# A change to a kernel

A Trainium2 kernel in raw Bass. Each change is traced through the code before it is run; then its result is given, and at the end why.

## The inputs

From the reference program:

~~~python
kernel_name = 'mk_vit_tower_d1_tok_img1024_r4_948af3'
~~~

The reference program's inputs, by name, type and shape:

~~~text
x: float32 [16, 3, 96, 96]
L0_tok_W: float32 [256, 768]
L0_tok_b: float32 [256]
L0_tok_cls_token: float32 [1, 1, 256]
L0_tok_pos_enc: float32 [1, 37, 256]
L0_attn_wq: float32 [256, 256]
L0_attn_wk: float32 [256, 256]
L0_attn_wv: float32 [256, 256]
L0_attn_wo: float32 [256, 256]
L0_ffn_gate_w: float32 [8, 256]
L0_ffn_w_gate: float32 [1024, 256]
L0_ffn_w_up: float32 [1024, 256]
L0_ffn_w_down: float32 [256, 1024]
L0_ffn_A1: float32 [8, 16, 256]
L0_ffn_B1: float32 [8, 1024, 16]
L0_ffn_A3: float32 [8, 16, 256]
L0_ffn_B3: float32 [8, 1024, 16]
L0_ffn_A2: float32 [8, 16, 1024]
L0_ffn_B2: float32 [8, 256, 16]
~~~

## The kernel

This version passes the check below. Parts that the changes do not touch are left out, as marked.

~~~python
from contextlib import ExitStack
import numpy as np
import concourse.bass as bass
from concourse import mybir
ALU = mybir.AluOpType
ACT = mybir.ActivationFunctionType
AX_X = mybir.AxisListType.X
F32 = mybir.dt.float32
F32R = mybir.dt.float32r
BF16 = mybir.dt.bfloat16
P = 128
IMAGES, CHANNELS, SIDE, PATCH = 16, 3, 96, 16
D = 256
F = 1024
EXPERTS, RANK = 8, 16
GRID = SIDE // PATCH
ROWS = GRID * GRID + 1
HALVES = 2
HALF_IMAGES = IMAGES // HALVES
GROUP_IMAGES = 3
GROUPS = -(-HALF_IMAGES // GROUP_IMAGES)
GR = GROUP_IMAGES * ROWS
GRE = GR + 1
HT = HALF_IMAGES * ROWS
HP = GROUPS * GR
HPE = HP + 1
KX = CHANNELS * PATCH * PATCH // P
KD = D // P
FT = F // P
EPS = 1e-5
SCORE_SCALE = float(D) ** -0.5
LORA_SCALE = 2.0
FAR = -1e30
LEAST = 1.1754944e-38
C_ID, C_MASK = 0, P
C_COS = C_MASK + GRE
C_SIN = C_COS + ROWS
C_ORDER = C_SIN + ROWS
C_ALL = C_ORDER + EXPERTS * EXPERTS
M_QK = 0
M_A13 = M_QK + KD * 4 * P
M_GATE = M_A13 + KD * 2 * P
M_B2 = M_GATE + KD * EXPERTS
M_ALL = M_B2 + KD * P
T_UP = 0
T_B13 = T_UP + 2 * KD * P
T_A2 = T_B13 + 2 * P
T_DOWN = T_A2 + P
T_ALL = T_DOWN + KD * P
NS = HALVES * FT
UP_PAIRS_FROM = FT + 5
WARM_UP = 8
PIECES = ((0, 1, 2, 4, KX), (0, 2, 4, KX))
EARLY_IN = (1, 2, 3)
STAGES = 5
STAGE = T_ALL
def vit_block(nc, patches, embed_w, value_w, small_w, ffn_w, const, table, out):
    ctx = ExitStack()
    with ctx:
        def sb(name, shape, dt=F32, where=ctx):
            return where.enter_context(nc.sbuf_tensor(name, shape, dt))
        def pair(name, cols, where=ctx):
            return [sb(f"{name}_{part}", [P, cols], F32R, where) for part in ("hi", "lo")]
        def sem(name):
            return ctx.enter_context(nc.semaphore(name))
        def as_f32(ap):
            return ap.bitcast(F32)
        cst = sb("cst", [P, C_ALL])
# ... lines 69 to 98 left out
        mask = [sb(f"mask{h}", [P, 2, HT]) for h in range(HALVES)]
        weight = sb("weight", [P, 2, HT])
        slot_in = sb("slot_in", [P, 2, 2, HT])
        slot_inr = pair("slot_inr", 4 * HT)
        zeros = slot_inr[0][:, 0:512]
        act_ring = sb("act_ring", [P, 2, 2, HT])
        actr = [pair(f"actr{i}", 2 * HT) for i in range(2)]
        mix_ring = sb("mix_ring", [P, 2, HT])
        mixr = [pair(f"mixr{i}", HT) for i in range(2)]
# ... lines 108 to 126 left out
        bank = [ctx.enter_context(nc.psum_tensor(f"bank{i}", [P, 512], F32)) for i in range(8)]
        def part_of(parts, a, b):
            return [p[:, a:b] for p in parts]
        def embed_load(i):
            at = [k * D for k in PIECES[0][i:i + 2]]
            return (f"w{i}", embed_w[:, at[0]:at[1]], part_of(embed, *at))
        def patch_load(h, i):
            at = [k * HP for k in PIECES[h][i:i + 2]]
            return (f"x{h}_{i}", patches[:, h, at[0]:at[1]], part_of(xhalf[h], *at))
        LOADS = [load for i in range(len(PIECES[0]) - 1) for load in (embed_load(i), patch_load(0, i))]
        LOADS += [patch_load(1, 0), patch_load(1, 1)]
        half_qk = M_A13 // 2
        LOADS += [("q_w", small_w[:, 0:half_qk], part_of(small, 0, half_qk)),
                  ("k_w", small_w[:, half_qk:M_A13], part_of(small, half_qk, M_A13)),
                  ("valout", value_w, part_of(valout, 0, 2 * KD * D)), patch_load(1, 2)]
        LOADS += [("rest_w", small_w[:, M_A13:M_ALL], part_of(small, M_A13, M_ALL))]
        LOADS += [(f"ffn{t}", ffn_w[:, t, :], part_of(ffn[t], 0, T_ALL)) for t in range(FT)]
        NAMES = [name for name, *_ in LOADS]
        EARLY = len(early_at)
        def place_of(i):
            return (i, 1) if i < EARLY else (EARLY + (i - EARLY) % STAGES, (i - EARLY) // STAGES + 1)
        places = early_at + stage
        load_at = {name: (places[place_of(i)[0]][:, 0:src.shape[1]], src, parts)
                   for i, (name, src, parts) in enumerate(LOADS)}
        loaded = [sem(f"place{i}_loaded") for i in range(len(places))]
        hi_done = sem("staged_hi_done")
        lo_done = {name: sem(f"{name}_lo_done") for name in NAMES}
        s_const, s_table = sem("const_loaded"), sem("table_loaded")
        s_rows, s_ident, s_pads, s_mhalf = sem("table_summed"), sem("ident_bf_ready"), sem("pads_cleared"), sem("minus_half_ready")
        tok_mm, tok_copied, resid_ready = sem("tok_mm"), sem("tok_copied"), sem("resid_ready")
        vo_mm, vo_hi, vo_lo = sem("vo_mm"), sem("vo_hi_ready"), sem("vo_lo_ready")
        stats_ready, moments_ready, spread_ready = sem("stats_ready"), sem("moments_ready"), sem("spread_ready")
        rstd_ready, xnorm_ready, shift_ready = sem("rstd_ready"), sem("xnorm_ready"), sem("shift_ready")
        xT_mm, xT_hi, xT_lo = sem("xT_mm"), sem("xT_hi_ready"), sem("xT_lo_ready")
        qk_mm, rot_read, rot_ready = sem("qk_mm"), sem("rot_read"), [sem("queries_rotated"), sem("keys_rotated")]
        qk_hi, queries_lo, keys_lo = sem("qk_hi_ready"), sem("queries_lo_ready"), sem("keys_lo_ready")
        v_mm, v_hi, v_lo = sem("v_mm"), sem("v_hi_ready"), sem("v_lo_ready")
        s_mm, s_masked, s_negtop = sem("scores_mm"), sem("scores_masked"), sem("neg_top_ready")
        p_ready, inv_ready = sem("probs_ready"), sem("inv_total_ready")
        pT_mm, pT_hi, pT_lo, pv_mm = sem("pT_mm"), sem("pT_hi_ready"), sem("pT_lo_ready"), sem("pv_mm")
        h2_ready = sem("h2_ready")
        gate_mm, ranks_mm, logits_ready = sem("gate_mm"), sem("ranks_mm"), sem("logits_ready")
        gap_ready, tanh_ready, slots_ready = sem("gap_ready"), sem("gap_tanh_ready"), sem("slots_ready")
        chosen_ready = sem("chosen_ready")
        ranks_ready = sem("ranks_ready")
        mask_mm, mask_ready = sem("mask_mm"), sem("mask_ready")
        weight_mm, weight_ready = sem("weight_mm"), sem("weight_ready")
        slot_in_ready, slot_hi, slot_lo = sem("slot_in_ready"), sem("slot_hi_ready"), sem("slot_lo_ready")
        mask2_ready = sem("mask2_ready")
        gate1_mm, up1_mm, gate2_mm, up2_mm = sem("gate1_mm"), sem("up1_mm"), sem("gate2_mm"), sem("up2_mm")
        silu1, silu2, act1, act2 = sem("silu1_done"), sem("silu2_done"), sem("act1_done"), sem("act2_done")
        actw, act_hi, act_lo = sem("act_weighted"), sem("act_hi_ready"), sem("act_lo_ready")
        mixed, mix_hi, mix_lo = sem("mixed"), sem("mix_hi_ready"), sem("mix_lo_ready")
        down_mm, low_mm = sem("down_mm"), sem("low_mm")
        low_masked, low_ready, low_hi, low_lo = sem("low_masked"), sem("low_ready"), sem("low_hi_ready"), sem("low_lo_ready")
        y_mm, y_act, y_dve, s_out = sem("y_mm"), sem("y_act_copied"), sem("y_dve_copied"), sem("stored")
        s_chain = sem("dve_chain")
        s_warm, s_zeros = sem("table_warm"), sem("zeros_ready")
        ident = cst[:, C_ID:C_ID + P]
        def tok_psum(h, g):
            return bank[g][0:GR, 0:D] if h == 0 else bank[4 + g // 2][0:GR, (g % 2) * D:(g % 2) * D + D]
        vo_bank = bank[1]
        def up_bank(n, w):
            return bank[4 * (n % 2) * (n == 1 or n >= UP_PAIRS_FROM) + w]
        low_bank = bank[2:4]
        def y_bank(h, m):
            return bank[(4, 6)[h] + m]
        def xT_bank(n, k):
            return bank[(0, 4, 0, 6)[n] + k]
        def rope_bank(s, parity):
            return bank[(6, 2)[s] + parity]
        def v_bank(h, g):
            return bank[(0, 6)[h] + g // 2][0:GR, (g % 2) * D:(g % 2) * D + D]
        def score_bank():
            return bank[2]
        def pT_bank():
            return bank[3]
        def rank_bank(h, w):
            return bank[(4, 6)[h] + w]
        def mask_bank(s):
            return bank[6 + s]
        def weight_bank(h, s):
            return bank[(4, 6)[h] + s]
        def logit_psum(h):
            return rank_bank(h, 1)[0:GR, HT:HT + GROUPS * EXPERTS]
        def group_rows(g):
            return min(GR, HT - g * GR)
        block = ctx.enter_context(nc.Block())
        @block.sync
        def _(sp):
            for i, name in enumerate(NAMES):
                if i >= EARLY + STAGES:
                    sp.wait_ge(hi_done, i - STAGES + 1)
                    sp.wait_ge(lo_done[NAMES[i - STAGES]], 1)
                slot, src, _parts = load_at[name]
                sp.dma_start(slot, src).then_inc(loaded[place_of(i)[0]], 16)
                if name == f"x0_{len(PIECES[0]) - 2}":
                    sp.dma_start(table_sb[:], table).then_inc(s_table, 16)
                elif name == "x1_1":
                    sp.dma_start(cst[:], const).then_inc(s_const, 16)
            for h in range(HALVES):
# ... lines 228 to 233 left out
        def _(pool):
            def inv_std(n):
                for g in range(GROUPS):
                    pool.wait_ge(spread_ready, GROUPS * n + g + 1)
                    nc.gpsimd.tensor_tensor(rstd[:, n % 2, g:g + 1], spread[:, n % 2, g:g + 1], minus_half[:, 0:1],
                                            ALU.pow).then_inc(rstd_ready, 1)
            def lo_part(name):
                pool.wait_ge(hi_done, NAMES.index(name) + 1)
                slot, _src, (hi, lo) = load_at[name]
                nc.gpsimd.tensor_tensor(lo, slot, as_f32(hi), ALU.subtract).then_inc(lo_done[name], 1)
            def embed_rows():
                pool.wait_ge(s_rows, 1)
                for g in range(GROUPS):
                    pool.wait_ge(tok_copied, g + 1)
                    nc.gpsimd.tensor_tensor(resid[1][:, g, :], resid[1][:, g, :], table_sb[:, 0, :],
                                            ALU.add).then_inc(resid_ready, 1)
            def rotated(h, s):
                pool.wait_ge(rot_read, 8 * h + 4 * (s + 1))
                nc.gpsimd.tensor_tensor(rot[s][0][:], rot[s][0][:], rot[s][1][:], ALU.subtract).then_inc(rot_ready[s], 1)
                nc.gpsimd.tensor_tensor(rot[s][2][:], rot[s][2][:], rot[s][3][:], ALU.add).then_inc(rot_ready[s], 1)
            def qk_lo_part(h, s):
                for parity in range(2):
                    pool.wait_ge(qk_hi, 4 * h + 2 * s + parity + 1)
                    at = (2 * parity + s) * HPE
                    nc.gpsimd.tensor_tensor(qk[1][:, at:at + HT], rot[s][2 * parity][:],
                                            as_f32(qk[0][:, at:at + HT]), ALU.subtract).then_inc((queries_lo, keys_lo)[s], 1)
            def second_mask(h):
                pool.wait_ge(slot_in_ready, 4 * (h + 1))
                nc.gpsimd.tensor_tensor(mask[h][:, 1, :], mask[h][:, 1, :], mask[h][:, 0, :],
                                        ALU.add).then_inc(mask2_ready, 1)
            def weigh_slot(n, slot):
                pool.wait_ge(weight_ready, 2 * (n // FT + 1))
                pool.wait_ge((act1, act2)[slot], n + 1)
                at = act_ring[:, n % 2, slot, :]
                nc.gpsimd.tensor_tensor(at, at, weight[:, slot, :], ALU.mult).then_inc(actw, 1)
            def mix(n):
                for slot in range(2):
                    weigh_slot(n, slot)
                pool.wait_ge(actw, 2 * (n + 1))
                if n >= 2:
                    pool.wait_ge(mix_hi, n - 1)
                    pool.wait_ge(mix_lo, n - 1)
                nc.gpsimd.tensor_tensor(mix_ring[:, n % 2, :], act_ring[:, n % 2, 0, :],
                                        act_ring[:, n % 2, 1, :], ALU.add).then_inc(mixed, 1)
            nc.gpsimd.memset(as_f32(zeros), 0.0).then_inc(s_zeros, 1)
            nc.gpsimd.memset(minus_half[:], -0.5).then_inc(s_mhalf, 1)
            pool.wait_ge(s_mhalf, 1)
# ... lines 281 to 287 left out
            for i in range(4):
                for part in qk:
                    last = nc.gpsimd.memset(as_f32(part[:, i * HPE + HT:(i + 1) * HPE]), 0.0)
            last.then_inc(s_pads, 1)
            lo_part("x1_2")
# ... lines 293 to 304 left out
            lo_part("ffn3")
            for n in range(NS - 1):
                mix(n)
                if n == 2:
# ... lines 309 to 313 left out
                elif n == 7:
                    second_mask(1)
                if n == NS - 2:
                    weigh_slot(n + 1, 0)
        @block.scalar
        def _(act):
            act.wait_ge(s_mhalf, 1)
            nc.scalar.activation(neg_top[:], minus_half[:], ACT.Exp).then_inc(s_warm, 1)
            def hi_part(name):
                i = NAMES.index(name)
                at, count = place_of(i)
                act.wait_ge(loaded[at], 16 * count)
                if name == f"ffn{EARLY_IN[0]}":
                    for first in NAMES[:EARLY]:
                        act.wait_ge(lo_done[first], 1)
                slot, _src, (hi, _lo) = load_at[name]
                nc.scalar.activation(hi, slot, ACT.Copy).then_inc(hi_done, 1)
            def embed_copy():
                for g in range(GROUPS):
                    act.wait_ge(tok_mm, GROUPS + max(g + 1, 2))
                    nc.scalar.activation(resid[1][:, g, :], tok_psum(1, g), ACT.Copy).then_inc(tok_copied, 1)
            def normalise(n):
                act.wait_ge(shift_ready, n // 2 + 1)
                for g in range(GROUPS):
                    nc.scalar.activation(xnorm[1][:, g, :], resid[1][:, g, :], ACT.Identity, bias=shift[:, g:g + 1],
                                         scale=rstd[:, 1, g:g + 1]).then_inc(xnorm_ready, 1)
            def xT_hi_part(n):
                act.wait_ge(xT_mm, n + 1)
                for k in range(KD):
                    nc.scalar.activation(xT[n % 2][0][:, k * HPE:k * HPE + HP], xT_bank(n, k)[:, 0:HP],
                                         ACT.Copy).then_inc(xT_hi, 1)
            def v_hi_part(h):
                act.wait_ge(v_mm, h + 1)
                if h:
                    act.wait_ge(pv_mm, GROUPS * h)
                for g in range(GROUPS):
                    nc.scalar.activation(val[0][0:GR, g * D:(g + 1) * D], v_bank(h, g), ACT.Copy).then_inc(v_hi, 1)
            def qk_hi_part(h, s):
                if h and s == 0:
                    act.wait_ge(s_mm, h)
                for parity in range(2):
                    act.wait_ge(rot_ready[s], 2 * h + parity + 1)
                    at = (2 * parity + s) * HPE
                    nc.scalar.activation(qk[0][:, at:at + HT], rot[s][2 * parity][:], ACT.Copy).then_inc(qk_hi, 1)
            def exp_scores(h):
                act.wait_ge(s_negtop, h + 1)
                if h:
                    act.wait_ge(inv_ready, h)
                for g in range(GROUPS):
                    nc.scalar.activation(scores[:, g, :], scores[:, g, :], ACT.Exp, bias=neg_top[:, g:g + 1],
                                         accum_out=total[:, g:g + 1]).then_inc(p_ready, 1)
            def pT_hi_part(h):
                act.wait_ge(pT_mm, h + 1)
                if h:
                    act.wait_ge(pv_mm, GROUPS * h)
                nc.scalar.activation(probsT[0][0:GR, :], pT_bank()[0:GR, 0:HP], ACT.Copy).then_inc(pT_hi, 1)
            def ranks_copy(h):
                act.wait_ge(ranks_mm, h + 1)
                if h:
                    act.wait_ge(slot_in_ready, 4 * h)
                for w in range(2):
                    nc.scalar.activation(ranks[:, w, :], rank_bank(h, w)[:, 0:HT], ACT.Copy).then_inc(ranks_ready, 1)
            def gap_to_tanh(h):
                act.wait_ge(gap_ready, h + 1)
                nc.scalar.activation(gap_tanh[:], gap[:], ACT.Tanh, scale=0.5).then_inc(tanh_ready, 1)
            def mask_copy(h):
                act.wait_ge(mask_mm, h + 1)
                for s in range(2):
                    nc.scalar.activation(mask[h][:, s, :], mask_bank(s)[:, 0:HT], ACT.Copy,
                                         scale=LORA_SCALE).then_inc(mask_ready, 1)
            def weight_copy(h):
                act.wait_ge(weight_mm, h + 1)
                if h:
                    act.wait_ge(actw, 2 * FT)
                for s in range(2):
                    nc.scalar.activation(weight[:, s, :], weight_bank(h, s)[:, 0:HT], ACT.Copy).then_inc(weight_ready, 1)
            def slot_hi_part(h):
                if h:
                    act.wait_ge(up2_mm, FT)
                for s in range(2):
                    for w in range(2):
                        act.wait_ge(slot_in_ready, 4 * h + 2 * s + w + 1)
                        at = slice((2 * s + w) * HT, (2 * s + w + 1) * HT)
                        nc.scalar.activation(slot_inr[0][:, at], slot_in[:, s, w, :], ACT.Copy).then_inc(slot_hi, 1)
            def silu(n, slot):
                if slot == 0:
                    act.wait_ge(gate1_mm, n + 1)
                    if n >= 2:
                        act.wait_ge(mixed, n - 1)
                        act.wait_ge(act_lo, n - 1)
                else:
                    act.wait_ge(gate2_mm, n + 1)
                nc.scalar.activation(act_ring[:, n % 2, slot, :], up_bank(n, 0)[:, 0:HT],
                                     ACT.Silu).then_inc((silu1, silu2)[slot], 1)
            def hi_parts(n):
                act.wait_ge(actw, 2 * (n + 1))
                if n >= 2:
                    act.wait_ge(down_mm, n - 1)
                nc.scalar.activation(actr[n % 2][0][:], act_ring[:, n % 2, :, :].rearrange("p s t -> p (s t)"),
                                     ACT.Copy).then_inc(act_hi, 1)
                act.wait_ge(mixed, n + 1)
                nc.scalar.activation(mixr[n % 2][0][:], mix_ring[:, n % 2, :], ACT.Copy).then_inc(mix_hi, 1)
            def low_hi_part(h):
                act.wait_ge(low_ready, h + 1)
                nc.scalar.activation(lowr[0][:], low_sum, ACT.Copy).then_inc(low_hi, 1)
            def y_copy(h):
                act.wait_ge(y_mm, KD * h + 1)
                nc.scalar.activation(yT[:, 0, :], y_bank(h, 0)[:, 0:HT], ACT.Copy).then_inc(y_act, 1)
            for name in NAMES[:NAMES.index("x1_0")]:
                hi_part(name)
            hi_part("x1_0")
            hi_part("x1_1")
            hi_part("q_w")
            hi_part("k_w")
            xT_hi_part(0)
            hi_part("valout")
            hi_part("x1_2")
            hi_part("rest_w")
            act.wait_ge(s_pads, 1)
            qk_hi_part(0, 0)
            act.wait_ge(vo_mm, 1)
            nc.scalar.activation(vo[0][:], vo_bank[:, :], ACT.Copy).then_inc(vo_hi, 1)
            qk_hi_part(0, 1)
            hi_part("ffn0")
            embed_copy()
            exp_scores(0)
            v_hi_part(0)
            pT_hi_part(0)
            normalise(1)
            hi_part("ffn1")
            xT_hi_part(1)
            hi_part("ffn2")
            hi_part("ffn3")
            xT_hi_part(2)
            hi_part("ffn4")
            qk_hi_part(1, 0)
            hi_part("ffn5")
            ranks_copy(0)
            qk_hi_part(1, 1)
            mask_copy(0)
            slot_hi_part(0)
            gap_to_tanh(0)
            hi_part("ffn6")
            exp_scores(1)
            weight_copy(0)
            for n in range(NS + 1):
                if n == FT:
                    slot_hi_part(1)
                if n < NS:
                    silu(n, 0)
                if n >= 1:
# ... lines 465 to 467 left out
                if n == 0:
                    v_hi_part(1)
                if n < NS:
                    silu(n, 1)
                if n == 0:
# ... lines 473 to 489 left out
        def _(dve):
            chain = [0]
            def link(ins):
                chain[0] += 1
                ins.then_inc(s_chain, 1)
                dve.wait_ge(s_chain, chain[0])
            def lo_part(name):
                dve.wait_ge(hi_done, NAMES.index(name) + 1)
                slot, _src, (hi, lo) = load_at[name]
                nc.vector.tensor_tensor(lo, slot, as_f32(hi), ALU.subtract).then_inc(lo_done[name], 1)
            def moments_behind(h, n, g, written):
                if 1 <= g <= GROUPS:
                    dve.wait_ge(written, GROUPS * h + g)
                    nc.vector.bn_stats(stats[:, n % 2, g - 1, :], resid[h][:, g - 1, :]).then_inc(stats_ready, 1)
                if g >= 2:
                    dve.wait_ge(stats_ready, GROUPS * n + g - 1)
                    if n >= 2:
                        dve.wait_ge(xnorm_ready, GROUPS * (n - 1))
                    nc.vector.bn_aggr(moments[:, n % 2, g - 2, :], stats[:, n % 2, g - 2, :]).then_inc(moments_ready, 1)
                    dve.wait_ge(moments_ready, GROUPS * n + g - 1)
                    nc.vector.tensor_scalar(spread[:, n % 2, g - 2:g - 1], moments[:, n % 2, g - 2, 1:2], EPS, None,
                                            ALU.add).then_inc(spread_ready, 1)
            def shift_of(n):
                dve.wait_ge(rstd_ready, GROUPS * (n + 1))
                nc.vector.scalar_tensor_tensor(out=shift[:], in0=moments[:, n % 2, :, 0], scalar=-1.0,
                                               in1=rstd[:, n % 2, :], op0=ALU.mult, op1=ALU.mult).then_inc(shift_ready, 1)
            def normalise(h, n):
                if n >= 2:
                    dve.wait_ge(xT_mm, n - 1)
                for g in range(GROUPS):
                    dve.wait_ge(rstd_ready, GROUPS * n + g + 1)
                    nc.vector.tensor_scalar(xnorm[n % 2][:, g, :], resid[h][:, g, :], moments[:, n % 2, g, 0:1],
                                            rstd[:, n % 2, g:g + 1], ALU.subtract, ALU.mult).then_inc(xnorm_ready, 1)
            def embed_rows(h):
                for g in range(GROUPS + 2):
                    if g < GROUPS and h == 0:
                        dve.wait_ge(tok_mm, g + 1)
                        nc.vector.tensor_tensor(resid[0][:, g, :], tok_psum(0, g), table_sb[:, 0, :],
                                                ALU.add).then_inc(resid_ready, 1)
                    moments_behind(h, h, g, resid_ready)
            def xT_lo_part(n):
                for k in range(KD):
                    dve.wait_ge(xT_hi, KD * n + k + 1)
                    at = slice(k * HPE, k * HPE + HP)
                    nc.vector.tensor_tensor(xT[n % 2][1][:, at], xT_bank(n, k)[:, 0:HP],
                                            as_f32(xT[n % 2][0][:, at]), ALU.subtract).then_inc(xT_lo, 1)
            def rotate(h, s, parities=(0, 1)):
                if h:
                    dve.wait_ge((queries_lo, keys_lo)[s], 2 * h)
                for i, parity, at in ((0, 0, C_COS), (2, 0, C_SIN), (1, 1, C_SIN), (3, 1, C_COS)):
                    if parity not in parities:
                        continue
                    dve.wait_ge(qk_mm, 4 * h + 2 * s + parity + 1)
                    factor = cst[:, at:at + ROWS].unsqueeze(1).to_broadcast([P, HALF_IMAGES, ROWS])
                    nc.vector.tensor_tensor(rot[s][i][:].rearrange("p (b t) -> p b t", t=ROWS),
                                            rope_bank(s, parity)[:, 0:HT].rearrange("p (b t) -> p b t", t=ROWS),
                                            factor, ALU.mult).then_inc(rot_read, 1)
            def rotated_keys(h):
                dve.wait_ge(rot_read, 8 * (h + 1))
                nc.vector.tensor_tensor(rot[1][0][:], rot[1][0][:], rot[1][1][:], ALU.subtract).then_inc(rot_ready[1], 1)
                nc.vector.tensor_tensor(rot[1][2][:], rot[1][2][:], rot[1][3][:], ALU.add).then_inc(rot_ready[1], 1)
            def keys_lo_part():
                for parity in range(2):
                    dve.wait_ge(qk_hi, 3 + parity)
                    at = (2 * parity + 1) * HPE
                    nc.vector.tensor_tensor(qk[1][:, at:at + HT], rot[1][2 * parity][:],
                                            as_f32(qk[0][:, at:at + HT]), ALU.subtract).then_inc(keys_lo, 1)
            def v_lo_part(h):
                for g in range(GROUPS):
                    dve.wait_ge(v_hi, GROUPS * h + max(g + 1, 2))
                    at = slice(g * D, (g + 1) * D)
                    nc.vector.tensor_tensor(val[1][0:GR, at], v_bank(h, g), as_f32(val[0][0:GR, at]),
                                            ALU.subtract).then_inc(v_lo, 1)
            def mask_scores(h):
                dve.wait_ge(s_mm, h + 1)
                if h:
                    dve.wait_ge(pT_mm, h)
                nc.vector.scalar_tensor_tensor(
                    out=scores[:], in0=score_bank()[0:GR, 0:GROUPS * GRE].rearrange("p (g t) -> p g t", t=GRE),
                    scalar=SCORE_SCALE, in1=cst[0:GR, C_MASK:C_MASK + GRE].unsqueeze(1).to_broadcast([GR, GROUPS, GRE]),
                    op0=ALU.mult, op1=ALU.add).then_inc(s_masked, 1)
                dve.wait_ge(s_masked, h + 1)
                dve.wait_ge(s_warm, 1)
                nc.vector.tensor_reduce(neg_top[:], scores[:], AX_X, ALU.max, negate=True).then_inc(s_negtop, 1)
            def inv_sums(h):
                dve.wait_ge(p_ready, GROUPS * (h + 1))
                if h:
                    dve.wait_ge(h2_ready, GROUPS * h)
                nc.vector.reciprocal(inv_total[:], total[:]).then_inc(inv_ready, 1)
            def pT_lo_part(h):
                dve.wait_ge(pT_hi, h + 1)
                nc.vector.tensor_tensor(probsT[1][0:GR, :], pT_bank()[0:GR, 0:HP], as_f32(probsT[0][0:GR, :]),
                                        ALU.subtract).then_inc(pT_lo, 1)
            def add_attention(h, steps=range(GROUPS + 2)):
                dve.wait_ge(inv_ready, h + 1)
                for g in steps:
                    if g < GROUPS:
                        dve.wait_ge(pv_mm, GROUPS * h + max(g + 1, 2))
                        nc.vector.scalar_tensor_tensor(out=resid[h][:, g, :], in0=v_bank(h, g),
                                                       scalar=inv_total[:, g:g + 1], in1=resid[h][:, g, :],
                                                       op0=ALU.mult, op1=ALU.add).then_inc(h2_ready, 1)
                    moments_behind(h, 2 + h, g, h2_ready)
            def choose(h):
# ... lines 593 to 598 left out
                link(nc.vector.tensor_tensor(versus[:], logits[:].unsqueeze(2).to_broadcast(all_pairs),
                                             logits[:].unsqueeze(3).to_broadcast(all_pairs), ALU.subtract))
                order = cst[0:GR, C_ORDER:C_ORDER + EXPERTS * EXPERTS]
                link(nc.vector.tensor_tensor(versus[:].rearrange("p g e j -> p g (e j)"),
                                             versus[:].rearrange("p g e j -> p g (e j)"),
                                             order.unsqueeze(1).to_broadcast([GR, GROUPS, EXPERTS * EXPERTS]), ALU.is_ge))
                link(nc.vector.tensor_reduce(place[:], versus[:], AX_X, ALU.add))
                if h:
                    dve.wait_ge(mask_mm, h)
                places = place[:].unsqueeze(3).to_broadcast([GR, GROUPS, EXPERTS, RANK])
                nc.vector.tensor_scalar(chosen_x[:, 0], places, 0.0, None, ALU.is_equal).then_inc(chosen_ready, 1)
                dve.wait_ge(chosen_ready, 2 * h + 1)
                nc.vector.scalar_tensor_tensor(out=chosen_x[:, 1], in0=places, scalar=1.0, in1=chosen_x[:, 0],
                                               op0=ALU.is_equal, op1=ALU.subtract).then_inc(chosen_ready, 1)
                link(nc.vector.scalar_tensor_tensor(out=second[:], in0=place[:], scalar=1.0, in1=logits[:],
                                                    op0=ALU.is_equal, op1=ALU.mult))
                link(nc.vector.tensor_reduce(best[:, 1, :], second[:], AX_X, ALU.add))
                if h:
                    dve.wait_ge(tanh_ready, h)
                nc.vector.tensor_tensor(gap[:], best[:, 0, :], best[:, 1, :], ALU.subtract).then_inc(gap_ready, 1)
            def weigh(h):
                dve.wait_ge(tanh_ready, h + 1)
                for s, sign in enumerate((0.5, -0.5)):
                    nc.vector.tensor_scalar(slot_w[:, s, :], gap_tanh[:], sign, 0.5, ALU.mult, ALU.add).then_inc(s_chain, 1)
                chain[0] += 2
                dve.wait_ge(s_chain, chain[0])
                if h:
                    dve.wait_ge(weight_mm, h)
                nc.vector.tensor_copy(slot_wx[:], slot_w[:].unsqueeze(3).to_broadcast([GR, 2, GROUPS, P])).then_inc(slots_ready, 1)
            def slot_inputs(h, s):
                dve.wait_ge(mask_ready, 2 * h + s + 1)
                for w in range(2):
                    dve.wait_ge(ranks_ready, 2 * h + w + 1)
                    nc.vector.tensor_tensor(slot_in[:, s, w, :], ranks[:, w, :], mask[h][:, s, :],
                                            ALU.mult).then_inc(slot_in_ready, 1)
            def slot_lo_part(h, s):
                for w in range(2):
                    dve.wait_ge(slot_hi, 4 * h + 2 * s + w + 1)
                    at = slice((2 * s + w) * HT, (2 * s + w + 1) * HT)
                    nc.vector.tensor_tensor(slot_inr[1][:, at], slot_in[:, s, w, :], as_f32(slot_inr[0][:, at]),
                                            ALU.subtract).then_inc(slot_lo, 1)
            def gated(n, slot):
                if slot == 0:
                    dve.wait_ge(silu1, n + 1)
                    dve.wait_ge(up1_mm, n + 1)
                else:
                    dve.wait_ge(silu2, n + 1)
                    dve.wait_ge(up2_mm, n + 1)
                at = act_ring[:, n % 2, slot, :]
                nc.vector.tensor_tensor(at, up_bank(n, 1)[:, 0:HT], at, ALU.mult).then_inc((act1, act2)[slot], 1)
            def lo_parts(n):
                if n >= 2:
                    dve.wait_ge(down_mm, n - 1)
                dve.wait_ge(act_hi, n + 1)
                nc.vector.tensor_tensor(actr[n % 2][1][:], act_ring[:, n % 2, :, :].rearrange("p s t -> p (s t)"),
                                        as_f32(actr[n % 2][0][:]), ALU.subtract).then_inc(act_lo, 1)
                dve.wait_ge(mix_hi, n + 1)
                nc.vector.tensor_tensor(mixr[n % 2][1][:], mix_ring[:, n % 2, :], as_f32(mixr[n % 2][0][:]),
                                        ALU.subtract).then_inc(mix_lo, 1)
            def last_mix():
                n = NS - 1
                dve.wait_ge(act2, n + 1)
                at = act_ring[:, n % 2, :, :]
                nc.vector.tensor_tensor(at[:, 1, :], at[:, 1, :], weight[:, 1, :], ALU.mult).then_inc(actw, 1)
                dve.wait_ge(actw, 2 * (n + 1))
                nc.vector.tensor_tensor(mix_ring[:, n % 2, :], at[:, 0, :], at[:, 1, :], ALU.add).then_inc(mixed, 1)
            def low_sums(h):
                dve.wait_ge(slot_lo, 4 * HALVES)
                dve.wait_ge(mask2_ready, h + 1)
                if h:
                    dve.wait_ge(s_out, 16 * KD * h)
                for s in range(2):
                    dve.wait_ge(low_mm, 2 * h + s + 1)
                    nc.vector.tensor_tensor(low[:, s, :], low_bank[s][:, 0:HT], mask[h][:, s, :],
                                            ALU.mult).then_inc(low_masked, 1)
                dve.wait_ge(low_masked, 2 * (h + 1))
                if h:
                    dve.wait_ge(low_lo, h)
                nc.vector.tensor_tensor(low_sum, low[:, 0, :], low[:, 1, :], ALU.add).then_inc(low_ready, 1)
            def low_lo_part(h):
                dve.wait_ge(low_hi, h + 1)
                nc.vector.tensor_tensor(lowr[1][:], low_sum, as_f32(lowr[0][:]), ALU.subtract).then_inc(low_lo, 1)
            def y_copy(h):
                dve.wait_ge(y_mm, KD * (h + 1))
                nc.vector.tensor_copy(yT[:, 1, :], y_bank(h, 1)[:, 0:HT]).then_inc(y_dve, 1)
            for i in range(len(PIECES[0]) - 1):
                lo_part(f"x0_{i}")
            dve.wait_ge(s_table, 16)
            nc.vector.tensor_tensor(table_sb[:, 0, :], table_sb[:, 0, :], table_sb[:, 1, :], ALU.add).then_inc(s_rows, 1)
            dve.wait_ge(s_rows, 1)
            embed_rows(0)
            normalise(0, 0)
            lo_part("x1_1")
            xT_lo_part(0)
            lo_part("valout")
            rotate(0, 0)
            rotate(0, 1)
            rotated_keys(0)
            keys_lo_part()
            dve.wait_ge(vo_hi, 1)
            nc.vector.tensor_tensor(vo[1][:], vo_bank[:, :], as_f32(vo[0][:]), ALU.subtract).then_inc(vo_lo, 1)
            lo_part("ffn0")
            mask_scores(0)
            embed_rows(1)
            v_lo_part(0)
            inv_sums(0)
            pT_lo_part(0)
            shift_of(1)
            add_attention(0, range(GROUPS))
            xT_lo_part(1)
            add_attention(0, range(GROUPS, GROUPS + 2))
            dve.wait_ge(s_const, 16)
            nc.vector.tensor_copy(ident_bf[:], ident).then_inc(s_ident, 1)
            normalise(0, 2)
# ... lines 713 to 723 left out
            lo_part("ffn5")
            for n in range(NS + 1):
                if n == FT:
                    slot_lo_part(1, 0)
                    slot_lo_part(1, 1)
                if n < NS:
                    gated(n, 0)
                if n >= 1:
                    lo_parts(n - 1)
                if n == 0:
                    v_lo_part(1)
                if n < NS:
                    gated(n, 1)
                if n == NS - 1:
                    last_mix()
                if n == 0:
# ... lines 740 to 763 left out
        def _(pe):
            def product(dst, w, x, start, stop, open_bank=False):
                nc.tensor.matmul(dst, w[0], x[0], start=start, stop=False, skip_group_check=open_bank)
                nc.tensor.matmul(dst, w[0], x[1], start=False, stop=False, skip_group_check=open_bank)
                return nc.tensor.matmul(dst, w[1], x[0], start=False, stop=stop, skip_group_check=open_bank)
            def cols(parts, a, b, rows=P):
                return [p[0:rows, a:b] for p in parts]
            def split(name):
                pe.wait_ge(hi_done, NAMES.index(name) + 1)
                pe.wait_ge(lo_done[name], 1)
# ... lines 774 to 788 left out
            def value_out():
                split("valout")
                pe.wait_ge(xT_lo, KD)
                for m in range(KD):
                    for k in range(KD):
                        last = product(vo_bank[:, m * D:(m + 1) * D], cols(valout, k * D + m * P, k * D + (m + 1) * P),
                                       cols(valout, (KD + k) * D, (KD + k + 1) * D), k == 0, k == KD - 1)
                last.then_inc(vo_mm, 1)
            def transpose_rows(n):
                pe.wait_ge(s_const, 16)
                pe.wait_ge(resid_ready, GROUPS * HALVES if n else GROUPS)
                if n == 2:
                    pe.wait_ge(h2_ready, GROUPS)
# ... lines 802 to 809 left out
            def queries_keys(h, s):
# ... lines 811 to 814 left out
                elif s == 0:
                    pe.wait_ge(rot_read, 4)
                else:
                    pe.wait_ge(s_masked, 1)
                    pe.wait_ge(pT_lo, 1)
# ... lines 820 to 825 left out
            def values(h):
                pe.wait_ge(vo_lo, 1)
                if h == 0:
                    pe.wait_ge(xT_lo, KD)
                else:
                    pe.wait_ge(mask_ready, 2)
                for g in range(GROUPS):
                    for k in range(KD):
                        at = k * HPE + g * GR
                        last = product(v_bank(h, g), cols(xT[h], at, at + GR), cols(vo, k * D, (k + 1) * D),
                                       k == 0, k == KD - 1)
                last.then_inc(v_mm, 1)
            def score(h):
# ... lines 839 to 841 left out
                if h == 0:
                    pe.wait_ge(rot_read, 8)
                else:
                    pe.wait_ge(rot_read, 16)
                for g in range(GROUPS):
# ... lines 847 to 851 left out
            def transpose_probs(h):
                pe.wait_ge(p_ready, GROUPS * (h + 1))
                for g in range(GROUPS):
                    last = nc.tensor.transpose(pT_bank()[0:GR, g * GR:(g + 1) * GR], scores[:, g, 0:GR],
                                               ident[0:GR, 0:GR])
                last.then_inc(pT_mm, 1)
            def weighted_values(h):
                pe.wait_ge(pT_lo, h + 1)
                for g in range(GROUPS):
                    pe.wait_ge(v_lo, GROUPS * h + max(g + 1, 2))
                    last = product(v_bank(h, g), cols(probsT, g * GR, (g + 1) * GR, GR),
                                   cols(val, g * D, (g + 1) * D, GR), True, True)
                    last.then_inc(pv_mm, 1)
            def router(h):
                split("rest_w")
                pe.wait_ge(xT_lo, KD * (h + 3))
                if h == 0:
                    pe.wait_ge(xT_lo, 2 * KD)
                x = xT[h]
                for g in range(GROUPS):
                    for k in range(KD):
                        at, gt = k * HPE + g * GR, M_GATE + k * EXPERTS
                        last = product(logit_psum(h)[:, g * EXPERTS:(g + 1) * EXPERTS], cols(x, at, at + GR),
                                       cols(small, gt, gt + EXPERTS), k == 0, k == KD - 1)
                last.then_inc(gate_mm, 1)
            def rank_products(h):
                x = xT[h]
                for w in range(2):
                    if w == 1:
                        pe.wait_ge(logits_ready, h + 1)
                    for k in range(KD):
                        at = M_A13 + (k * 2 + w) * P
                        last = product(rank_bank(h, w)[:, 0:HT], cols(small, at, at + P),
                                       cols(x, k * HPE, k * HPE + HT), k == 0, k == KD - 1)
                last.then_inc(ranks_mm, 1)
            def spread_masks(h):
                pe.wait_ge(chosen_ready, 2 * (h + 1))
                pe.wait_ge(s_ident, 1)
                if h == 0:
                    pe.wait_ge(rot_read, 12)
                else:
                    pe.wait_ge(ranks_ready, 2 * (h + 1))
                for s in range(2):
# ... lines 895 to 900 left out
            def spread_weights(h):
                pe.wait_ge(slots_ready, h + 1)
                if h == 0:
                    pe.wait_ge(ranks_ready, 2)
                else:
                    pe.wait_ge(mask_ready, 2 * (h + 1))
                for s in range(2):
                    for g in range(GROUPS):
                        rows = group_rows(g)
                        last = nc.tensor.transpose(weight_bank(h, s)[:, g * GR:g * GR + rows], slot_wx[0:rows, s, g, :],
                                                   ident[0:rows, 0:rows])
                last.then_inc(weight_mm, 1)
            def ffn_cols(t, at):
                return cols(ffn[t], at, at + P)
            def common(n, w):
                h, t = divmod(n, FT)
                if n == 0:
                    pe.wait_ge(xT_lo, 3 * KD)
                elif n == 1:
                    pe.wait_ge(weight_ready, 2)
                elif n == UP_PAIRS_FROM:
                    pe.wait_ge(y_act, 1)
                    pe.wait_ge(y_dve, 1)
                else:
                    pe.wait_ge((silu2, act2)[w], n if 2 < n < UP_PAIRS_FROM else n - 1)
                if h == 0 and w == 0:
                    split(f"ffn{t}")
                for k in range(KD):
                    product(up_bank(n, w)[:, 0:HT], ffn_cols(t, T_UP + (w * KD + k) * P),
                            cols(xT[h], k * HPE, k * HPE + HT), k == 0, False)
            def slot_part(n, slot, w):
                h, t = divmod(n, FT)
                if t == 0:
                    pe.wait_ge(slot_lo, 4 * h + 2 * slot + w + 1)
                if slot == 1:
                    pe.wait_ge((silu1, act1)[w], n + 1)
                x = (2 * slot + w) * HT
                product(up_bank(n, w)[:, 0:HT], ffn_cols(t, T_B13 + w * P), cols(slot_inr, x, x + HT),
                        False, True, slot == 1).then_inc(((gate1_mm, up1_mm), (gate2_mm, up2_mm))[slot][w], 1)
            def residual(h):
                if h == 0:
                    pe.wait_ge(act2, 2)
                else:
                    pe.wait_ge(weight_ready, 4)
                for m in range(KD):
                    for g in range(GROUPS):
                        rows = group_rows(g)
                        nc.tensor.matmul(y_bank(h, m)[:, g * GR:g * GR + rows], resid[h][:, g, m * P:(m + 1) * P],
                                         ident[0:GR, 0:rows], start=(g == 0), stop=False, skip_group_check=True)
            def down_ranks(n):
                h, t = divmod(n, FT)
                if t == 0:
                    if h == 0:
                        pe.wait_ge(pT_lo, 2)
                    else:
                        pe.wait_ge(low_masked, 2 * h)
                pe.wait_ge(act_lo, n + 1)
                for s in range(2):
                    last = product(low_bank[s][:, 0:HT], ffn_cols(t, T_A2), cols(actr[n % 2], s * HT, (s + 1) * HT),
                                   t == 0, t == FT - 1)
                    if t == FT - 1:
                        last.then_inc(low_mm, 1)
            def down(n):
                h, t = divmod(n, FT)
                if t == 0:
                    residual(h)
                pe.wait_ge(mix_lo, n + 1)
                for m in range(KD):
                    last = product(y_bank(h, m)[:, 0:HT], ffn_cols(t, T_DOWN + m * P),
                                   cols(mixr[n % 2], 0, HT), False, False, True)
                last.then_inc(down_mm, 1)
            def low_out(h):
                pe.wait_ge(low_lo, h + 1)
                for m in range(KD):
                    at = M_B2 + m * P
                    last = product(y_bank(h, m)[:, 0:HT], cols(small, at, at + P), cols(lowr, 0, HT), False, True, True)
                    last.then_inc(y_mm, 1)
            def keep_warm(times):
                for _ in range(times):
                    nc.tensor.matmul(bank[7][:, :], zeros[:, 0:P], zeros, start=True, stop=True)
            pe.wait_ge(s_zeros, 1)
            keep_warm(WARM_UP)
            embedding(0, range(0, 4))
            embedding(0, range(4, KX))
            embedding(1, range(0, 2))
            transpose_rows(0)
            embedding(1, range(2, 3))
            queries_keys(0, 0)
            queries_keys(0, 1)
            value_out()
            embedding(1, range(3, KX))
            score(0)
            values(0)
            transpose_probs(0)
            keep_warm(4)
            weighted_values(0)
            transpose_rows(1)
            keep_warm(6)
            queries_keys(1, 0)
            transpose_rows(2)
            queries_keys(1, 1)
            router(0)
            rank_products(0)
            pe.wait_ge(rot_read, 12)
            keep_warm(3)
            spread_masks(0)
            common(0, 0)
            common(0, 1)
# ... lines 1009 to 1013 left out
            common(1, 0)
            for n in range(NS + 2):
                if n == 0:
                    slot_part(0, 1, 0)
# ... lines 1018 to 1020 left out
                elif n == 1:
# ... lines 1022 to 1026 left out
                    slot_part(1, 1, 1)
                else:
                    if n < NS:
                        if n > 2:
                            common(n, 0)
# ... lines 1032 to 1037 left out
                    down_ranks(n - 2)
                    if n < NS:
                        slot_part(n, 1, 1)
                    down(n - 2)
# ... lines 1042 to 1052 left out
def kernel(x, L0_tok_W, L0_tok_b, L0_tok_cls_token, L0_tok_pos_enc, L0_attn_wq, L0_attn_wk, L0_attn_wv, L0_attn_wo,
# ... lines 1054 to 1059 left out
    def tiles(a):
        return a.reshape(-1, P, a.shape[1]).transpose(1, 0, 2)
    def flat(a):
        return a.reshape(P, -1)
# ... lines 1064 to 1084 left out
    pos = np.tile(np.asarray(L0_tok_pos_enc)[0], (GROUP_IMAGES, 1))
    image = np.tile(np.asarray(L0_tok_b)[None, :], (ROWS, 1))
    image[0] = np.asarray(L0_tok_cls_token)[0, 0]
    table = np.stack([pos, np.tile(image, (GROUP_IMAGES, 1))], axis=1)
# ... lines 1089 to 1102 left out
    args = [nc.dram_tensor(k, v.shape, F32, kind="ExternalInput").ap() for k, v in arrays.items()]
    out = nc.dram_tensor("out", (P, HALVES, KD, HT), F32, kind="ExternalOutput").ap()
# ... lines 1105 to 1109 left out
~~~

## The check

Each version is built for the chip and then run in the instruction-level simulator with its race detector on. The run must end, and the outputs must be finite and agree with the reference within bounds. A version can fail by a data race, a semaphore race, a deadlock, NaN or inf, wrong values, a read of memory that it has not written, or a refusal by the build. The simulator fills memory that was never written with NaN and refuses most reads of bytes that still belong to an earlier tile.

## Change 1, to the kernel above

~~~diff
--- before.py
+++ after.py
@@ -400,17 +400,18 @@
                     act.wait_ge(gate1_mm, n + 1)
                     if n >= 2:
                         act.wait_ge(mixed, n - 1)
-                        act.wait_ge(act_lo, n - 1)
+                        act.wait_ge(act_lo, 2 * (n - 1))
                 else:
                     act.wait_ge(gate2_mm, n + 1)
                 nc.scalar.activation(act_ring[:, n % 2, slot, :], up_bank(n, 0)[:, 0:HT],
                                      ACT.Silu).then_inc((silu1, silu2)[slot], 1)
             def hi_parts(n):
-                act.wait_ge(actw, 2 * (n + 1))
                 if n >= 2:
                     act.wait_ge(down_mm, n - 1)
-                nc.scalar.activation(actr[n % 2][0][:], act_ring[:, n % 2, :, :].rearrange("p s t -> p (s t)"),
-                                     ACT.Copy).then_inc(act_hi, 1)
+                for slot in range(2):
+                    act.wait_ge(actw, 2 * n + slot + 1)
+                    nc.scalar.activation(actr[n % 2][0][:, slot * HT:(slot + 1) * HT], act_ring[:, n % 2, slot, :],
+                                         ACT.Copy).then_inc(act_hi, 1)
                 act.wait_ge(mixed, n + 1)
                 nc.scalar.activation(mixr[n % 2][0][:], mix_ring[:, n % 2, :], ACT.Copy).then_inc(mix_hi, 1)
             def low_hi_part(h):
@@ -649,9 +650,11 @@
             def lo_parts(n):
                 if n >= 2:
                     dve.wait_ge(down_mm, n - 1)
-                dve.wait_ge(act_hi, n + 1)
-                nc.vector.tensor_tensor(actr[n % 2][1][:], act_ring[:, n % 2, :, :].rearrange("p s t -> p (s t)"),
-                                        as_f32(actr[n % 2][0][:]), ALU.subtract).then_inc(act_lo, 1)
+                for slot in range(2):
+                    dve.wait_ge(act_hi, 2 * n + slot + 1)
+                    at = slice(slot * HT, (slot + 1) * HT)
+                    nc.vector.tensor_tensor(actr[n % 2][1][:, at], act_ring[:, n % 2, slot, :],
+                                            as_f32(actr[n % 2][0][:, at]), ALU.subtract).then_inc(act_lo, 1)
                 dve.wait_ge(mix_hi, n + 1)
                 nc.vector.tensor_tensor(mixr[n % 2][1][:], mix_ring[:, n % 2, :], as_f32(mixr[n % 2][0][:]),
                                         ALU.subtract).then_inc(mix_lo, 1)
@@ -954,8 +957,8 @@
                         pe.wait_ge(pT_lo, 2)
                     else:
                         pe.wait_ge(low_masked, 2 * h)
-                pe.wait_ge(act_lo, n + 1)
                 for s in range(2):
+                    pe.wait_ge(act_lo, 2 * n + s + 1)
                     last = product(low_bank[s][:, 0:HT], ffn_cols(t, T_A2), cols(actr[n % 2], s * HT, (s + 1) * HT),
                                    t == 0, t == FT - 1)
                     if t == FT - 1:
~~~

### Trace

1. Diff by hunks.
- `silu`: the wait on `act_lo` goes from `n - 1` to `2 * (n - 1)`; it guards `act_ring[:, n % 2, slot, :]`.
- `hi_parts`: the single `actw >= 2 * (n + 1)` and one Copy of 2*HT columns become two Copies of HT columns, each behind `actw >= 2 * n + slot + 1`. `act_hi` now rises by 2 per n. The `down_mm` wait now comes first.
- `lo_parts`: one subtract becomes two halves, behind `act_hi >= 2 * n + slot + 1`; `act_lo` rises by 2 per n.
- `down_ranks`: the wait moves inside the `s` loop as `act_lo >= 2 * n + s + 1`.
Constants: HT = 8*37 = 296, FT = 8, NS = 16.

2. `silu` count. Do both halves of pair n-2 precede the overwrite of ring slot n % 2? At n = 2 the wait is 2, which is both halves of n = 0. At n = 8 it is 14, the total through n = 6. At n = 15 it is 28, the total through n = 13. `act_lo` is incremented only by the two subtracts of `lo_parts`, on the Vector queue. The `mixed >= n - 1` wait still covers the Pool reader, and ScalarE's own Copy precedes the subtract through `act_hi`. Closed.

3. Shapes and operands. `actr[n % 2][0][:, slot * HT:(slot + 1) * HT]` is [128, 296] in float32r, columns 0..295 or 296..591 of 592. `act_ring[:, n % 2, slot, :]` is [128, 296] in float32. The start offset 1184 bytes is a multiple of 4. The old rearranged view laid s before t, so each half lands in the same columns as before. PE reads `s * HT` to `(s + 1) * HT`, which matches. All operands are in SBUF, with no new buffer.

4. `act_hi` and `act_lo` as intermediate counts. `act_hi` comes from ScalarE only, and the Vector engine waits 1, 2 at n = 0, then 15, 16 at n = 7, then 31, 32 at n = 15. ScalarE and VectorE are strict FIFO per the Trainium skill, so count 2n+1 names the first half. PE waits `act_lo` 1 then 2 at n = 0, and 31 then 32 at n = 15, with one producer engine. The half that each wait names is the half that the next instruction reads, so these close.

5. Overwrite of `actr`. `hi_parts(n)` and `lo_parts(n)` write `actr[n % 2]` after `down_mm >= n - 1`, that is after `down(n - 2)`. PE issues `down_ranks(n - 2)` before `down(n - 2)`, and matmuls complete in program order. At n = 2 the wait is 1, at n = 15 it is 14. Moving the `down_mm` wait before the `actw` wait creates no cycle, since `down(n - 2)` needs only `mix_lo` and `act_lo` of n-2, plus, at a half's start, `residual` waits on `act2` or `weight_ready`. No deadlock is visible here; lines 465 to 467, 740 to 763 and 1042 to 1052 are left out and not guessed at.

6. `actw` as an intermediate count, pairs 0 to 14. Who increments it? In `weigh_slot` on Pool: slot 0 and then slot 1, called from `mix(n)` for n in `range(NS - 1)`. At n = 0 the counts are 1 and 2; at n = 7, 15 and 16; at n = 14, 29 and 30. With all increments from one in-order queue, count 2n+1 is slot 0 and the Copy of slot 0 sees the weighted value. While Pool multiplies slot 1 in place, ScalarE reads slot 0, a disjoint range; Pool's later add only reads. The Trainium skill warns that consecutive Pool instructions are not a barrier between cores, but completion of an instruction needs all eight cores and these waits rest on completion. For these pairs nothing else raises the count, provided the Vector engine's own increment is later, which step 7 examines.

7. Pair 15. `if n == NS - 2: weigh_slot(n + 1, 0)` puts slot 0 of pair 15 on Pool. Slot 1 is on the Vector engine in `last_mix`: `dve.wait_ge(act2, n + 1)` and then the multiply `.then_inc(actw, 1)`. The old reader waited for 32, which needs both increments in whichever order. The new reader waits for 31 before it copies slot 0. Does anything order Pool's increment before the Vector one?
- Pool's multiply waits `weight_ready >= 4` and `act1 >= 16`, after `mix(14)`.
- The Vector queue at n = 15 runs `gated(15, 0)`, `lo_parts(14)`, `gated(15, 1)`, `last_mix`. `lo_parts(14)` waits `mix_hi >= 15`, and ScalarE raises it after `mixed >= 15`. That orders `mix(14)` on Pool, so 30 counts are in before the Vector increment. It does not reach the instruction after it, Pool's slot 0 multiply of pair 15.
- `gated(15, 1)` waits `silu2 >= 16` and `up2_mm >= 16`. `silu(15, 1)` waits `gate2_mm >= 16`; the PE parts wait `silu1 >= 16` and `act1 >= 16`. These concern the Silu and the gating of slot 0, not its weighting.
- `last_mix` waits for `act2 >= 16`, raised by the Vector engine itself. Its `actw >= 32` wait stands after its own increment.
So the chain closes nowhere: 30 counts, then Pool's and the Vector engine's increments are unordered.

8. Does step 6 survive? The Vector increment follows `mix_hi >= 15`, thus follows ScalarE's waits for 29 and 30 in `hi_parts(14)`. It cannot meet them early. Only the wait for 31 at n = 15 is exposed.

9. Consequence at n = 15. `act.wait_ge(actw, 31)` can be met by the Vector engine's slot 1 product while Pool is still writing slot 0. ScalarE would then copy `act_ring[:, 1, 0, :]` unweighted or half-written. On ordinary timing Pool has a head start, since the Vector engine goes through the mix Copy, two subtracts for `actr` and one for `mixr`, `gated(15, 1)` and its own multiply. The values may therefore come out right in a given run. The ambiguity of the wait does not depend on that timing. The unordered read of slot 0 follows from the same fault, since no other edge from Pool's multiply precedes that Copy; the `mixed >= 16` wait comes after it.

10. Remaining place: `last_mix` reading slot 0 waits `actw >= 32`, which needs both increments, so it holds. `weight_copy(1)` waits 16, long before the Vector increment. Neither adds a fault.

11. Weighing. Shapes, `act_hi`, `act_lo`, ring reuse and PE waits hold. The one fault is `actw >= 31`, which two unordered increments from different engines can satisfy. A semaphore race is the expected first report, with the data race on `act_ring` slot 0 as its consequence; wrong values would need a less likely schedule. The forecast is a failure by semaphore race.

Verdict before the run: it fails with a semaphore race (chance of passing: 6 in 100).

### Result

The version failed with a semaphore race.

~~~text
SemaphoreRace: Activation (I-724) waits for semaphore $200 act_weighted >= 31, which can be met by Pool (I-356) (incremented it to 31) and also by DVE (I-1262) (incremented it to 32): on hardware the wait may pass after either.
~~~

## Trying a fix

Step 7 found it: Activation's I-724, waiting `act_weighted` >= 31, is the slot 0 wait of `hi_parts(15)`; Pool's I-356 is `weigh_slot(15, 0)`, DVE's I-1262 the multiply in `last_mix`. A repair must order that multiply after Pool's thirty-first increment.

~~~diff
--- before.py
+++ after.py
@@ -662,4 +662,5 @@
                 n = NS - 1
                 dve.wait_ge(act2, n + 1)
+                dve.wait_ge(actw, 2 * n + 1)
                 at = act_ring[:, n % 2, :, :]
                 nc.vector.tensor_tensor(at[:, 1, :], at[:, 1, :], weight[:, 1, :], ALU.mult).then_inc(actw, 1)
~~~

Vector now waits for 31 before its multiply, so only Pool can supply the first 31 and Vector's increment is always the thirty-second. No cycle shows: Pool's slot 0 product needs `act1` at 16, raised earlier on Vector, `weight_ready` and `mix(14)`, which `lo_parts(14)` already follows. The waits for 32 still hold. The left-out lines and a second fault behind the first report remain the risk, a small one. Chance of passing: 92 in 100.

The patched version passed the check.

The pass confirms that the added `actw` wait removes the reported race and closes no cycle in the simulator; the patched version was not run on a chip. It cures the fault and keeps the split. It gives up any overlap of pair 15's two weighting products. "A repair must order that multiply" is too strong: waiting for 32 before both Copies of `hi_parts(15)` would serve too, though the Copy of slot 0 would then wait for both products.

## Why change 1 failed

The wait for 31 counts Pool's increment for slot 0 and leaves out the Vector engine's. The Vector increment was ordered neither after that wait nor after Pool's increment. Before the change, `actw >= 32` needed both last increments, so their order did not matter.

A chip can be harmed: were the Vector multiply first, ScalarE could copy slot 0 before Pool's weighting is complete, and the wrong high part could reach `down_ranks`. `lo_parts(15)` stands behind the wait for 32 in `last_mix`, so the low part would make up for that high part, except for its own rounding and the product of the two low parts, which `product` leaves out. How likely that order is on a chip: not run.

The trace in hindsight. The forecast was right, and steps 7 and 8 decided it. Step 9's head start for Pool agrees with the run, where Pool reached 31 first. One sentence of step 5 claims too much: that `down(n - 2)` needs only `mix_lo` and `act_lo` of n-2, apart from the start of a half. On PE's in-order queue `slot_part(n, 1, 1)` stands before it and waits `act1 >= n + 1`. At the start of a half `down_ranks` also waits `pT_lo` or `low_masked`, and the change leaves both waits as they were. `hi_parts(n)` needs `act1` at n + 1 in any case, through its wait on `actw`, so the wait in `slot_part` adds no cycle and the conclusion stands. Step 5 left lines 465 to 467, 740 to 763 and 1042 to 1052 open; the pass of the patched version, which keeps the split, shows no deadlock there in the simulator. The data race that step 9 names as a consequence was not reported separately; with the Vector increment ordered after Pool's, the patched version lacks it.

To carry over. When one wait for a pair's full count is split into waits for each half, list every engine that increments that semaphore in the peeled last trip too. Where every increment of the semaphore is 1, as here, a wait that rests on a count short of the total is safe only where each increment that it leaves out is ordered after the wait, or after the increments that it counts.
